# A change to a kernel

A Trainium2 kernel in raw Bass for eight cores. Each change is traced through the code before it is run; then its result is given, and at the end why.

## The inputs

From the reference program:

~~~python
kernel_name = 'mk_prb_d2_jaxref_r8_879a21'
~~~

The reference program's inputs, by name, type and shape, before any split over the cores:

~~~text
L0_attn_inputs: float32 [4, 512, 512]
L0_attn_conv_w: float32 [3, 512, 384]
L0_attn_conv_b: float32 [384]
L0_attn_wq: float32 [128, 16, 64]
L0_attn_bq: float32 [16, 64]
L0_attn_wk: float32 [128, 16, 64]
L0_attn_bk: float32 [16, 64]
L0_attn_wv: float32 [128, 16, 64]
L0_attn_bv: float32 [16, 64]
L0_attn_wo: float32 [16, 64, 128]
L0_attn_bo: float32 [128]
L0_attn_proj_w: float32 [128, 512]
L0_attn_proj_b: float32 [512]
L0_ffn_W_base: float32 [512, 512]
L0_ffn_b_base: float32 [512]
L0_ffn_W_router: float32 [8, 512]
L0_ffn_A_stack: float32 [8, 16, 512]
L0_ffn_B_stack: float32 [8, 512, 16]
L1_attn_wq: float32 [512, 512]
L1_attn_bq: float32 [512]
L1_attn_wk: float32 [512, 512]
L1_attn_bk: float32 [512]
L1_attn_wv: float32 [512, 512]
L1_attn_bv: float32 [512]
L1_attn_wl: float32 [512, 512]
L1_attn_bl: float32 [512]
L1_ffn_qweight_gu: uint32 [64, 2752]
L1_ffn_qzeros_gu: uint32 [4, 344]
L1_ffn_scales_gu: float32 [4, 2752]
L1_ffn_g_idx_gu: int32 [512]
L1_ffn_qweight_down: uint32 [172, 512]
L1_ffn_qzeros_down: uint32 [10, 64]
L1_ffn_scales_down: float32 [10, 512]
L1_ffn_g_idx_down: int32 [1376]
~~~

## The kernel

This version passes the check below. Parts that the changes do not touch are left out, as marked.

~~~python
import math
from contextlib import ExitStack
import concourse.bass as bass
from concourse import mybir
F32 = mybir.dt.float32
BF16 = mybir.dt.bfloat16
U32 = mybir.dt.uint32
U16 = mybir.dt.uint16
U8 = mybir.dt.uint8
I32 = mybir.dt.int32
ALU = mybir.AluOpType
ACT = mybir.ActivationFunctionType
AX_X = mybir.AxisListType.X
P = 128
CORES = 8
BATCH, SEQ, D = 4, 512, 512
L = BATCH * SEQ // CORES
HALVES = SEQ // L
NT = L // P
KD = D // P
EPS = 1e-5
TAPS = 3
LC = L + TAPS - 1
NTC = -(-LC // P)
W = 128
H0, DH0 = 16, 64
HG = 4
NHG = H0 // HG
NBLK = L // P
STEPS = NHG * NBLK
NPAIR = H0 * DH0 // P
# ... lines 32 to 39 left out
R_WK = R_WQ + H0 * DH0
R_WV = R_WK + H0 * DH0
R_AR = R_WV + H0 * DH0
R_BASE = R_AR + KD * AR
R_WO = R_BASE + KD * D
R_PROJ = R_WO + NPAIR * W
# ... lines 46 to 59 left out
NG = P // TPG
NCH = NT
# ... lines 62 to 65 left out
FT = -(-INTER // P)
NPACK = 8
G_GU, G_D = D // P, INTER // P
GU_COLS = 2 * FT * P
GU_ROW = GU_COLS + GU_COLS // NPACK
D_ROW = D + D // NPACK
N_INDEX = KD + FT
C_SHIFT, C_LOW, C_ONES, N_CONTROL = N_INDEX, N_INDEX + 1, N_INDEX + 2, N_INDEX + 3
B_CONV, B_Q, B_K, B_V, B_O, B_Q1, B_K1 = 0, 3, 11, 19, 27, 28, 32
N_BF = 36
def spread(ap, n):
    return ap.unsqueeze(2).broadcast_to([ap.shape[0], ap.shape[1], n])
# ... lines 78 to 105 left out
            offset += self.bytes_of(shape, dt)
        return made
def layer0(nc, ctx, at, ps, x, w_conv_in, w_rest_in, bias_f, proj_b, base_b, ident, ident_bf, causal, iota8,
           w1_in, gu_packed_in, d_packed_in, gu_table, d_table, index_in, keep):
    x1, idf, w_conv, xin, w1, gu, idx, w1_loaded, w, dpk, sh, bf = (keep[n] for n in "x1 idf w_conv xin w1 gu idx w1_loaded w_rest dpk sh bf".split())
    def sem(name):
        return ctx.enter_context(nc.semaphore(name))
# ... lines 113 to 119 stand in the diff
    idb = sb("idb", [P, P], BF16)
# ... lines 121 to 128 stand in the diff
    mv = sb("mv", [P, NTC, 2])
    veps = sb("veps", [P, NTC])
    rstd = sb("rstd", [P, NTC])
    mhalf = sb("mhalf", [P, NTC])
    rmx = sb("rmx", [P, NT])
    rp = sb("rp", [P, NT, NE])
    rs = sb("rs", [P, NT])
    top = sb("top", [P, NT, 8])
    topi = sb("topi", [P, NT, 8], U32)
    topf = sb("topf", [P, NT, 8])
# ... lines 139 to 155 stand in the diff
    st_done, ve_ready, rstd_ready, xn_ready = sem("st_done"), sem("ve_ready"), sem("rstd_ready"), sem("xn_ready")
# ... lines 157 to 163 stand in the diff
    av_done, o_ready, wo_done = sem("av_done"), sem("o_ready"), sem("wo_done")
    hT_full, hT_ready, a_ready = sem("hT_full"), sem("hT_ready"), sem("a_ready")
    res_ready, base_full, x1_ready, st1_done = sem("res_ready"), keep["base_full"], sem("x1_ready"), keep["st1_done"]
# ... lines 167 to 177 stand in the diff
    AHEAD = 2
    gi, shift_gu, low, ones = sh[:, 0:N_INDEX], *(sh[:, n:n + 1].bitcast(U32) for n in (C_SHIFT, C_LOW, C_ONES))
    def gu_turned(dve, k):
        z = gu[:, k, GU_COLS:GU_ROW].bitcast(U32)
        dve.wait_ge(gu_in[k], 16)
        dve.tensor_scalar(z, z, ones, None, ALU.bitwise_xor).then_inc(gu_z_turned, 1)
    def gu_split(dve, k):
        zv = gu[:, k, GU_COLS:GU_ROW].bitcast(U32).rearrange("p (b n) -> p b n", b=2 * FT)
        halves = zt[:, k % 2, :].rearrange("p (b h n) -> p b h n", b=2 * FT, h=2)
        dve.wait_ge(gu_z_turned, k + 1)
        if k >= 2:
            dve.wait_ge(gu_sum, k - 1)
        dve.tensor_scalar(halves[:, :, 0, :], zv, low, None, ALU.bitwise_and).then_inc(gu_z_split, 1)
        dve.tensor_scalar(halves[:, :, 1, :], zv, 4, low, ALU.logical_shift_right, ALU.bitwise_and).then_inc(gu_z_split, 1)
    def gu_summed(dve, k):
        dve.wait_ge(gu_nib, k + 1)
        dve.wait_ge(gu_z_split, 2 * k + 2)
        v = pk[:, k, :].bitcast(U16)
        dve.tensor_tensor(v, v, zt[:, k % 2, :].bitcast(U16), ALU.add).then_inc(gu_sum, 1)
    def gu_scaled(dve, k, half):
        c = slice(half * GU_COLS // 2, (half + 1) * GU_COLS // 2)
        dve.wait_ge(gu_sum, k + 1)
        v = gu[:, k, c]
        dve.scalar_tensor_tensor(v, pk[:, k, :].bitcast(U8)[:, c], 16.0, v, ALU.subtract, ALU.mult).then_inc(gu_made, 1)
    keep["gu_steps"] = (gu_turned, gu_split, gu_summed, gu_scaled)
# ... lines 203 to 219 stand in the diff
        sp.dma_start(io8[:], iota8).then_inc(const_in, 16)
        def rest(n):
            c = slice(*REST_LOADS[n])
            sp.dma_start(w[:, c], w_rest_in[:, c]).then_inc(rest_in[n], 16)
        for n in range(3):
            rest(n)
        rest(3)
# ... lines 227 to 233 stand in the diff
            sp.dma_start(w1[:, c], w1_in[:, c]).then_inc(w1_loaded[n], 16)
        sp.dma_start(x1[:], x[1:1 + L, :].rearrange("(t p) d -> p t d", p=P)).then_inc(res_in, 16)
        sp.dma_start(brow[:], bass.AP(proj_b.tensor, 0, [[0, P], [1, D]])).then_inc(brow_in, 16)
        sp.dma_start(brow2[:], bass.AP(base_b.tensor, 0, [[0, P], [1, D]])).then_inc(brow_in, 16)
        sp.dma_start(dpk[:].rearrange("p n c -> p (n c)"), d_packed_in).then_inc(keep["dpk_in"], 16)
    def on_pool(pool):
        def gather(k):
            pool.indirect_dma_start(gu[:, k, :], None, gu_table, bass.IndirectOffsetOnAxis(idx[:, k:k + 1], 0)).then_inc(gu_in[k], 16)
# ... lines 242 to 254 stand in the diff
            pv = prob[:, s % 3, :].rearrange("p (h k) -> p h k", h=HG)
            pool.tensor_tensor(pv, pv, spread(rsum[:, s % 3, :], P), ALU.mult).then_inc(prob_ready, 1)
            if s == S_RESIDUAL:
                pool.wait_ge(brow_in, 32)
                pool.tensor_tensor(brow[:], brow[:], brow2[:], ALU.add).then_inc(brow_ready, 1)
                pool.wait_ge(brow_ready, 1)
                pool.wait_ge(res_in, 16)
            if S_RESIDUAL <= s < S_RESIDUAL + NT:
                t = s - S_RESIDUAL
                pool.tensor_tensor(x1[:, t, :], x1[:, t, :], brow[:], ALU.add).then_inc(res_ready, 1)
        pool.wait_ge(v_full, NHG)
# ... lines 266 to 268 left out
        for n in range(D_FIRST, D_SECOND):
            pool.indirect_dma_start(keep["d"][:, n, :], None, d_table, bass.IndirectOffsetOnAxis(idx[:, KD + n:KD + n + 1], 0)).then_inc(keep["d_in"][n], 16)
    def on_act(act):
        def bias(col, r=slice(0, P)):
            return bf[r, col:col + 1]
        def queries(hg):
            act.wait_ge(q_full, hg + 1)
# ... lines 276 to 294 stand in the diff
            for hp in range(2):
                act.activation(o[:, 2 * hg + hp, :], ps[:, AV, hp * L:(hp + 1) * L], ACT.Identity,
                               bias=bias(B_V + 2 * hg + hp)).then_inc(o_ready, 1)
        for k in range(0, KD, 2):
            act.wait_ge(xt_done, k + 1)
            act.activation(xT[:, k, :], ps[:, XT + k, 0:LC], ACT.Copy).then_inc(xT_act, 1)
        act.wait_ge(const_in, 16 * N_CONST)
# ... lines 302 to 320 stand in the diff
                act.wait_ge(router_chain, 2)
                act.activation(rp[:], rp[:], ACT.Exp).then_inc(router_exp, 1)
            if s == STEPS:
                act.wait_ge(hT_full, 1)
                act.activation(hT[:], ps[:, mm_bank("hT"), 0:L], ACT.Copy).then_inc(hT_ready, 1)
        act.wait_ge(wo_done, 1)
        act.activation(a[:], ps[:, mm_bank("wo"), 0:L], ACT.Identity, bias=bias(B_O)).then_inc(a_ready, 1)
    def on_dve(dve):
        def norm():
# ... lines 330 to 332 left out
            dve.wait_ge(zeroed, 1)
# ... lines 334 to 338 left out
            dve.tensor_scalar(veps[:], mv[:, :, 1], EPS, None, ALU.add).then_inc(ve_ready, 1)
            dve.wait_ge(rstd_ready, 1)
            for t in range(NTC):
                v = xin[0:tile_rows(t), t, :]
                dve.tensor_scalar(v, v, mv[0:tile_rows(t), t, 0:1], rstd[0:tile_rows(t), t:t + 1], ALU.subtract, ALU.mult).then_inc(xn_ready, 1)
        def indices():
            def step(n, ins):
                ins.then_inc(index_chain, 1)
                dve.wait_ge(index_chain, n)
            dve.wait_ge(index_loaded, 16)
            step(1, dve.tensor_copy(gf[:], gi))
            parts = ((slice(0, KD), G_GU), (slice(KD, KD + FT), G_D))
            for c, g in parts:
                e = dve.tensor_scalar(gn[:, c], gf[:, c], 0.0, float(g), ALU.is_lt, ALU.mult)
            step(2, e)
            step(3, dve.tensor_tensor(gf[:], gf[:], gn[:], ALU.add))
            for c, g in parts:
# ... lines 356 to 371 stand in the diff
            dve.tensor_copy(vh[:, :, hg * n:(hg + 1) * n], ps[:, mm_bank("v", hg), :].rearrange("p (b n) -> p b n", b=NBLK)).then_inc(v_ready, 1)
        def chain(n, ins):
            ins.then_inc(router_chain, 1)
            dve.wait_ge(router_chain, n)
        def router_shift():
            dve.wait_ge(har_ready, 1)
            chain(1, dve.tensor_reduce(rmx[:], har[:, :, ER:AR], AX_X, ALU.max))
            chain(2, dve.tensor_tensor(rp[:], har[:, :, ER:AR], spread(rmx[:], NE), ALU.subtract))
        def router_probs():
            dve.wait_ge(router_exp, 1)
            chain(3, dve.tensor_reduce(rs[:], rp[:], AX_X, ALU.add))
            chain(4, dve.reciprocal(rs[:], rs[:]))
            chain(5, dve.tensor_tensor(rp[:], rp[:], spread(rs[:], NE), ALU.mult))
# ... lines 385 to 393 left out
        def router_share():
            dve.tensor_tensor(rs[:], top[:, :, 0], top[:, :, 1], ALU.add)
            chain(8, dve.tensor_copy(topf[:], topi[:]))
            chain(9, dve.reciprocal(rs[:], rs[:]))
            chain(10, dve.tensor_tensor(wsel[:], top[:, :, 0:2], spread(rs[:], 2), ALU.mult))
        def router_combine():
            iov = io8[:].rearrange("p (t e) -> p t e", t=NT)
            for j in range(2):
                e = dve.tensor_tensor(eq[:, j, :, :], iov, spread(topf[:, :, j], NE), ALU.is_equal)
            chain(11, e)
            for j in range(2):
                e = dve.tensor_tensor(eq[:, j, :, :], eq[:, j, :, :], spread(wsel[:, :, j], NE), ALU.mult)
            chain(12, e)
            chain(R_STEPS, dve.tensor_tensor(comb[:], eq[:, 0, :, :], eq[:, 1, :, :], ALU.add))
        def router_weigh():
            for t in range(NT):
                hv = har[:, t, 0:ER].rearrange("p (e r) -> p e r", e=NE)
                dve.scalar_tensor_tensor(hv, hv, LORA_SCALE, spread(comb[:, t, :], RANK), ALU.mult, ALU.mult).then_inc(comb_ready, 1)
# ... lines 412 to 422 stand in the diff
                dve.wait_ge(prob_ready, s - 2)
            dve.reciprocal(rsum[:, s % 3, :], sums[:, s % 3, :]).then_inc(rsum_ready, 1)
        def probT_copy(s):
            dve.wait_ge(tr_full, s + 1)
# ... lines 427 to 447 stand in the diff
                probT_copy(s - 2)
            if s % NBLK == 1 and s // NBLK + AHEAD < NHG:
                values(s // NBLK + AHEAD)
# ... lines 451 to 457 stand in the diff
                gu_summed(dve, S_PREPARED[s])
            if s in S_SCALED:
                gu_scaled(dve, *S_SCALED[s])
        for t in range(NT):
            dve.wait_ge(base_full, t + 1)
            dve.wait_ge(res_ready, NT)
            dve.tensor_tensor(x1[:, t, :], ps[:, BASE + t, :], x1[:, t, :], ALU.add).then_inc(x1_ready, 1)
# ... lines 465 to 470 left out
            dve.tensor_scalar(keep["veps1"][:, t:t + 1], keep["mv1"][:, t, 1:2], EPS, None, ALU.add).then_inc(keep["ve1_ready"], 1)
    def on_pe(pe):
# ... lines 473 to 479 left out
        def convolution():
            for j in range(TAPS):
                for k in range(KD):
# ... lines 483 to 489 left out
                    for m in range(3):
                        last = pe.matmul(ps[:, CONV[m], 0:L], w_conv[:, c + m * W:c + (m + 1) * W], xT[:, k, j:j + L], start=first, stop=end)
                        if end:
                            last.then_inc(conv_full, 1)
        def project_q(hg):
            if hg == 0:
                pe.wait_ge(conv_ready, 1)
                pe.wait_ge(rest_in[0], 16)
# ... lines 498 to 505 stand in the diff
            last.then_inc(q_full, 1)
        def project_k(hg):
            if hg == 0:
                pe.wait_ge(conv_ready, 2)
                pe.wait_ge(rest_in[1], 16)
            elif hg == 1:
                pe.wait_ge(har_ready, 1)
            else:
                pe.wait_ge(v_ready, hg)
            for hp in range(2):
                c = R_WK + (2 * hg + hp) * P
                last = pe.matmul(ps[:, mm_bank("k", hg), hp * L:(hp + 1) * L], w[:, c:c + P], conv[:, 1, :], start=True, stop=True)
            last.then_inc(k_full, 1)
        def project_v(hg):
            pe.wait_ge(q_ready, 2 * hg + 2)
            if hg == 0:
                pe.wait_ge(conv_ready, 3)
                pe.wait_ge(rest_in[2], 16)
            n = HG * DH0
            for b in range(NBLK):
                last = pe.matmul(ps[:, mm_bank("v", hg), b * n:(b + 1) * n], conv[:, 2, b * P:(b + 1) * P],
                                 w[:, R_WV + hg * n:R_WV + (hg + 1) * n], start=True, stop=True)
            last.then_inc(v_full, 1)
# ... lines 529 to 536 stand in the diff
                    last = pe.matmul(ps[:, mm_bank("ar"), t * AR:(t + 1) * AR], xT[:, k, tokens(t)], w[:, R_AR + k * AR:R_AR + (k + 1) * AR],
# ... lines 538 to 543 stand in the diff
            if t == NT - 1:
                last.then_inc(base_read, 1)
        def scores(s):
# ... lines 547 to 561 stand in the diff
            if s >= 1:
                pe.wait_ge(probT_ready, s)
            for h in range(HG):
                last = pe.transpose(ps[:, PT, h * P:(h + 1) * P], prob[:, s % 3, h * P:(h + 1) * P], idf[:])
            last.then_inc(tr_full, 1)
        def weighted(s):
            hg, b = s // NBLK, s % NBLK
            pe.wait_ge(probT_ready, s + 1)
            if b == 0:
                pe.wait_ge(v_ready, hg + 1)
                if hg > 0:
                    pe.wait_ge(o_ready, 2 * hg)
            for h in range(HG):
                r, c = DH0 * (h % 2), h // 2 * L + b * P
                last = pe.matmul(ps[r:r + DH0, AV, c:c + P], vh[:, b, (hg * HG + h) * DH0:(hg * HG + h + 1) * DH0],
                                 probT[:, s % 2, h * P:(h + 1) * P], start=True, stop=True, skip_group_check=True)
            last.then_inc(av_done, 1)
        def out_proj(hg):
            pe.wait_ge(o_ready, 2 * hg + 2)
            if hg == 0:
                pe.wait_ge(v_ready, NHG)
                pe.wait_ge(rest_in[5], 16)
            for hp in range(2):
                n = 2 * hg + hp
                last = pe.matmul(ps[:, mm_bank("wo"), 0:L], w[:, R_WO + n * W:R_WO + (n + 1) * W], o[:, n, :], start=(n == 0), stop=(n == NPAIR - 1), skip_group_check=True)
            if hg == NHG - 1:
# ... lines 588 to 595 stand in the diff
        pe.wait_ge(ident_in, 16)
        transposes_in()
        convolution()
        project_q(0)
        project_k(0)
        project_v(0)
        project_ar()
        project_q(1)
# ... lines 604 to 633 stand in the diff
            pe.matmul(ps[:, BASE + t, :], a[:, t * P:(t + 1) * P], w[:, R_PROJ:R_PROJ + D], start=False, stop=True, skip_group_check=True).then_inc(base_full, 1)
    return on_sync, on_pool, on_act, on_dve, on_pe
def layer1(nc, ctx, at, ps, bias_f, bv1, d_table, qk_dram, out, keep):
    x1, idf, w1, gu, d, idx, mv, w1_loaded, dpk, sh, bf = (keep[n] for n in "x1 idf w1 gu d idx mv1 w1_loaded dpk sh bf".split())
    def sem(name):
        return ctx.enter_context(nc.semaphore(name))
    sb = at.small
# ... lines 641 to 644 left out
    th, gs, h = at.row(at.w1 + 2 * third, (("th", [P, 2, L], F32), ("gs", [P, 2, L], F32), ("h", [P, NH, L], F32)))
    vb, xT, xn, qb, kb, vp3, qk3 = at.row(at.stage, (
        ("vb", [P, NCH, NG, 2, TPG, 2, DH1], BF16), ("xT1", [P, KD, L], F32), ("xn1", [P, NT, D], F32),
        ("qb", [KS, H1, L], BF16), ("kb", [KS, H1, L], BF16), ("vp3", [P, NCH, NG, 3, DH1], BF16), ("qk3", [P, NQK, 3, L], BF16)))
# ... lines 649 to 652 left out
    rf = at("rf", [P, 2, L], F32, at.rest + 4 * FT * D_ROW)
    bvb = at("bvb", [P, D], F32, at.stage + STAGE - 4 * D)
    mx, sm, rs = at.row(at.stage + 32768 + 4096, (("mx1", [P, NCH, NG], F32), ("sm1", [P, NCH, NG], F32), ("rs1", [P, NCH, NG], F32)))
    veps = keep["veps1"]
    rstd = sb("rstd1", [P, NT])
    mhalf = sb("mhalf1", [P, NT])
    MM, ACC, SC, OUT = 0, 2, 4, 6
    TR, XT = SC, SC
    carry = carrier_of(nc, ctx, "carrier1")
    const_in, qk_in, out_out = sem("const1_in"), sem("qk_in"), sem("out_out")
    qk_out = [sem("q_out"), sem("k_out")]
# ... lines 664 to 669 left out
    s_ = {n: sem(n) for n in names.split()}
# ... lines 671 to 675 left out
    shift, low, ones = (sh[:, n:n + 1].bitcast(U32) for n in (C_SHIFT, C_LOW, C_ONES))
# ... lines 677 to 679 left out
    def on_sync(sp):
        sp.dma_start(bvb[:], bass.AP(bv1.tensor, 0, [[0, P], [1, D]])).then_inc(const_in, 16)
        for u in range(NQK):
            sp.wait_ge(s_["lo_ready"], u + 1)
            sp.dma_start(qk_dram[u // NQ, u % NQ].rearrange("w p t -> p w t"), qk3[:, u, :, :]).then_inc(qk_out[u // NQ], 16)
            if u % NQ == NQ - 1:
                n, dst, parts = ((0, qb, QPARTS), (1, kb, KPARTS))[u // NQ]
                sp.wait_ge(qk_out[n], 16 * NQ)
                for place, part in enumerate(parts):
                    src = bass.AP(qk_dram.tensor, (n * NQ * 3 + part) * P * L, [[HPT * L, DH1], [3 * P * L, NQ], [1, HPT * L]])
                    own = dst[place:KS:len(parts), :, :].rearrange("p (u h) t -> p u (h t)", h=HPT)
                    sp.dma_start(own, src).then_inc(qk_in, 16)
        for t in range(NT):
            sp.wait_ge(s_["y_done"], t + 1)
            sp.dma_start(out[t * P:(t + 1) * P, :], x1[:, t, :]).then_inc(out_out, 16)
        sp.wait_ge(out_out, 16 * NT)
    def on_pool(pool):
# ... lines 697 to 707 left out
        def normalise(c):
            pool.wait_ge(s_["rs_ready"], c + 1)
            pool.tensor_tensor(S[:, c, :, :], S[:, c, :, :], spread(rs[:, c, :], H1), ALU.mult).then_inc(s_["p_ready"], 1)
# ... lines 711 to 713 left out
        def context(c):
            pool.wait_ge(s_["ct_ready"], c + 1)
            v = x1[:, c, :].rearrange("p (h d) -> p h d", d=DH1)
            pool.tensor_tensor(v, v, ct[:, 0, :, :].rearrange("p d h -> p h d"), ALU.add).then_inc(s_["x1c_ready"], 1)
# ... lines 718 to 725 left out
        for u in range(NQK):
            last_qk(u)
            g = slice(u % NQ * (NG // NQ), (u % NQ + 1) * (NG // NQ))
# ... lines 729 to 732 left out
        after = {3: (normalise, 0), 4: (normalise, 1), 5: (last_part, 0), 6: (last_part, 1), 9: (context, 0), 10: (context, 1)}
        for f, c in ((normalise, 0), (normalise, 1), (last_part, 0), (last_part, 1), (context, 0), (context, 1)):
            f(c)
    def on_act(act):
        def qk_parts(u):
            act.wait_ge(s_["qk_full"], u + 1)
            act.activation(qk3[:, u, 0, :], ps[:, MM + u % 2, 0:L], ACT.Identity, bias=bf[:, B_Q1 + u:B_Q1 + u + 1]).then_inc(s_["hi_ready"], 1)
# ... lines 740 to 747 left out
        def place_l(c):
            act.wait_ge(s_["vl_ready"], c + 1)
            act.wait_ge(s_["zeroed1"], NQK)
            for q in range(TPG):
                r = slice(32 * q, 32 * q + 32)
                last = act.activation(vb[r, c, :, 1, q, 0, :], vp3[r, c, :, 2, :], ACT.Copy)
            last.then_inc(s_["v_l_placed"], 1)
        def exps(c):
            act.wait_ge(s_["sub_ready"], 2 * c + 2)
            v = S[:, c, :, :].rearrange("p g t -> p (g t)")
            act.activation(v, v, ACT.Exp, scale=DH1 ** -0.5).then_inc(s_["exp_ready"], 1)
# ... lines 759 to 772 left out
        def gate_tanh(m):
# ... lines 774 to 776 left out
            act.activation(th[:, m % 2, :], ps[:, MM + m % 2, 0:L], ACT.Tanh, scale=0.5).then_inc(s_["th_done"], 1)
        for k in range(0, KD, 2):
            act.wait_ge(s_["xt_done1"], k + 1)
            act.activation(by_place(xT[:, k, :]), by_token(ps[:, XT + k, 0:L]), ACT.Copy).then_inc(s_["xT_act1"], 1)
# ... lines 781 to 788 left out
        at = {3: ((exps, 0),), 4: ((exps, 1),), 5: ((prob_hi, 0), (prob_mid, 0)), 6: ((prob_hi, 1), (prob_mid, 1)), 7: ((o_copy, 0),), 8: ((o_copy, 1),)}
# ... lines 790 to 794 left out
    def on_dve(dve):
        def norm():
            for t in range(NT):
                dve.wait_ge(s_["rstd_ready1"], t + 1)
                dve.tensor_scalar(xn[:, t, :].rearrange("p (b r) -> p b r", b=NPACK), x1[:, t, :].rearrange("p (r b) -> p b r", b=NPACK),
                                  mv[:, t, 0:1], rstd[:, t:t + 1], ALU.subtract, ALU.mult).then_inc(s_["xn_ready1"], 1)
        def rest(u):
# ... lines 802 to 804 left out
            dve.scalar_tensor_tensor(rf[:, u % 2, :], ps[:, MM + u % 2, 0:L], bf[:, B_Q1 + u:B_Q1 + u + 1], qk3[:, u, 0, :], ALU.add, ALU.subtract).then_inc(s_["r_ready"], 1)
        def value_rows(c):
            dve.wait_ge(const_in, 16)
            dve.wait_ge(s_["v_full1"], c + 1)
            dve.tensor_tensor(yf[:, c, :], ps[:, MM + c % 2, :], bvb[:], ALU.add).then_inc(s_["y_ready"], 1)
            dve.wait_ge(s_["y_ready"], c + 1)
            dve.transpose(vT[:, c, :], yf[:, c, :]).then_inc(s_["vT_ready"], 1)
        def place_hm(c):
            dve.wait_ge(s_["vm_ready"], c + 1)
            dve.wait_ge(s_["zeroed1"], NQK)
            for q in range(TPG):
                r = slice(32 * q, 32 * q + 32)
                last = dve.tensor_copy(vb[r, c, :, 0, q, :, :], vp3[r, c, :, 0:2, :])
            last.then_inc(s_["v_hm_placed"], 1)
        def max_sub(c):
            dve.wait_ge(s_["sc_full1"], c + 1)
            for hf in range(2):
                g = slice(hf * HB, (hf + 1) * HB)
                v = ps[:, SC + hf, :].rearrange("p (g t) -> p g t", t=H1)
                dve.tensor_reduce(mx[:, c, g], v, AX_X, ALU.max).then_inc(s_["mx_ready1"], 1)
            for hf in range(2):
                g = slice(hf * HB, (hf + 1) * HB)
                v = ps[:, SC + hf, :].rearrange("p (g t) -> p g t", t=H1)
                dve.wait_ge(s_["mx_ready1"], 2 * c + 2)
                dve.tensor_tensor(S[:, c, g, :], v, spread(mx[:, c, g], H1), ALU.subtract).then_inc(s_["sub_ready"], 1)
        def sums(c):
            dve.wait_ge(s_["exp_ready"], c + 1)
            dve.tensor_reduce(sm[:, c, :], S[:, c, :, :], AX_X, ALU.add).then_inc(s_["sum_ready"], 1)
# ... lines 833 to 840 left out
        def fold(c):
# ... lines 842 to 844 left out
            for hf in range(2):
                v = ps[:, TR + hf, :].rearrange("p (n w d) -> p n d w", w=2, d=DH1)
                dve.tensor_reduce(cx[:, hf * HB:(hf + 1) * HB, :], v, AX_X, ALU.add).then_inc(s_["cx_ready"], 1)
# ... lines 848 to 851 left out
        def d_nibbles():
            dve.wait_ge(keep["dpk_in"], 16)
            v = dpk[:].rearrange("p n c -> p (n c)")
            dve.tensor_scalar(v, v, shift, low, ALU.logical_shift_right, ALU.bitwise_and).then_inc(s_["d_nib"], 1)
        def d_prepared():
            for n in range(FT):
                dve.wait_ge(d_in[n], 16)
            z, half = d[:, :, D:D_ROW].bitcast(U32), D // NPACK
# ... lines 860 to 862 left out
            dve.tensor_scalar(dzt[:, :, 0:half], z, low, None, ALU.bitwise_and).then_inc(s_["d_z_split"], 1)
            dve.tensor_scalar(dzt[:, :, half:2 * half], z, 4, low, ALU.logical_shift_right, ALU.bitwise_and).then_inc(s_["d_z_split"], 1)
# ... lines 865 to 867 left out
            dve.tensor_tensor(v, v, dzt[:].rearrange("p n c -> p (n c)").bitcast(U16), ALU.add).then_inc(s_["d_sum"], 1)
        def d_scaled(n):
            dve.wait_ge(s_["d_sum"], 1)
            v = d[:, n, 0:D]
            dve.scalar_tensor_tensor(v, dpk[:, n, :].bitcast(U8), 16.0, v, ALU.subtract, ALU.mult).then_inc(s_["d_made"], 1)
        def gated(m):
            b = m % 2
            dve.wait_ge(s_["th_done"], m + 1)
            dve.scalar_tensor_tensor(gs[:, b, :], th[:, b, :], 1.0, ps[:, MM + b, 0:L], ALU.add, ALU.mult).then_inc(s_["gs_done"], 1)
# ... lines 877 to 879 left out
            dve.tensor_tensor(by_token(h[:, m % NH, :]), by_place(gs[:, b, :]), by_place(ps[:, MM + b, L:2 * L]), ALU.mult).then_inc(s_["h_ready"], 1)
        norm()
        for k in range(1, KD, 2):
            dve.wait_ge(s_["xt_done1"], k + 1)
            dve.tensor_copy(by_place(xT[:, k, :]), by_token(ps[:, XT + k, 0:L])).then_inc(s_["xT_dve1"], 1)
# ... lines 885 to 899 left out
        before = {3: ((max_sub, 0),), 4: ((sums, 0), (max_sub, 1)), 5: ((turn, 0), (sums, 1), (prob_rest, 0)), 6: ((turn, 1), (prob_rest, 1))}
        after = {8: ((fold, 0),), 9: ((fold, 1),)}
# ... lines 902 to 910 left out
        for t in range(NT):
# ... lines 912 to 914 left out
            dve.scalar_tensor_tensor(v, ps[:, ACC + t, :].rearrange("p (b i) -> p b i", b=2), 0.5, v, ALU.mult, ALU.add).then_inc(s_["y_done"], 1)
    def on_pe(pe):
# ... lines 917 to 922 left out
        def project_qk(u):
# ... lines 924 to 927 left out
            for k in range(KD):
# ... lines 929 to 932 left out
                last = pe.matmul(ps[:, MM + u % 2, 0:L], w1[:, c:c + P], xT[:, k, :], start=(k == 0), stop=(k == KD - 1))
            last.then_inc(s_["qk_full"], 1)
        def project_v(c):
            pe.wait_ge(w1_loaded[2], 16)
            pe.wait_ge(s_["r_ready"], NQK - 1 + c)
            for k in range(KD):
                n = (2 * KD + k) * D
                last = pe.matmul(ps[:, MM + c % 2, :], xT[:, k, c * P:(c + 1) * P], w1[:, n:n + D], start=(k == 0), stop=(k == KD - 1))
            last.then_inc(s_["v_full1"], 1)
        def scores(c):
            pe.wait_ge(qk_in, 16 * (len(QPARTS) + len(KPARTS)))
            if c > 0:
                pe.wait_ge(s_["sub_ready"], 2 * c)
            for g in range(NG):
                for q in range(TPG):
                    t = c * P + NG * q + g
                    col = (g % HB) * H1
                    last = pe.matmul(ps[32 * q:32 * q + 32, SC + g // HB, col:col + H1], qb[:, :, t], kb[:, :, t],
                                     start=True, stop=True, skip_group_check=True)
            last.then_inc(s_["sc_full1"], 1)
        def weighted(c):
            pe.wait_ge(s_["pl_ready"], c + 1)
            pe.wait_ge(s_["v_hm_placed"], c + 1)
            pe.wait_ge(s_["v_l_placed"], c + 1)
            if c > 0:
                pe.wait_ge(s_["o_ready1"], 2 * c)
            for g in range(NG):
                out_g = ps[:, OUT + g // HB, (g % HB) * H1:(g % HB + 1) * H1]
                p3 = [pp[:, c, n, g * H1:(g + 1) * H1] for n in range(3)]
                v_hm, v_l0 = (vb[:, c, g, n, :, :, :].rearrange("p q w d -> p (q w d)") for n in range(2))
                for n in range(3):
                    pe.matmul(out_g, v_hm, p3[n], start=(n == 0), stop=False, skip_group_check=True)
                last = pe.matmul(out_g, v_l0, p3[0], start=False, stop=True, skip_group_check=True)
            last.then_inc(s_["av_done1"], 1)
# ... lines 967 to 1011 left out
def block_kernel(nc, x, w_conv_in, w_rest_in, bias_f, proj_b, base_b, w1_in, bv1, gu_packed_in, gu_table, d_packed_in, d_table, index_in,
                 ident, ident_bf, causal, iota8, out):
    qk_dram = nc.dram_tensor("qk_dram", [2, NQ, 3, P, L], BF16, kind="Internal").ap()
    with ExitStack() as ctx:
        at = Sbuf(nc)
# ... lines 1017 to 1019 left out
        at.w1 = at.room(4 * N_W1)
        keep["w_conv"], keep["xin"] = at.row(at.w1, (("w_conv", [P, N_CONV], F32), ("xin", [P, NTC, D], F32)))
        keep["w1"] = at("w1", [P, N_W1], F32, at.w1)
        at.rest = at.room(max(4 * N_REST, 4 * FT * (D_ROW + D // 4)))
        keep["w_rest"], keep["d"] = at("w_rest", [P, N_REST], F32, at.rest), at("d", [P, FT, D_ROW], F32, at.rest)
        at.stage = at.room(STAGE)
        keep["d_in"] = [ctx.enter_context(nc.semaphore(f"d_in{n}")) for n in range(FT)]
        keep["w1_loaded"] = [ctx.enter_context(nc.semaphore(f"w1_loaded{n}")) for n in range(3)]
        for n in ("gu_made", "dpk_in", "base_full", "st1_done", "ve1_ready"):
            keep[n] = ctx.enter_context(nc.semaphore(n))
        ps = ctx.enter_context(nc.psum_tensor("ps", [P, 8, 512], F32))
# ... lines 1031 to 1070 left out
def kernel(**inputs):
# ... lines 1072 to 1093 left out
    index = np.concatenate([a["L1_ffn_g_idx_gu"][by_nibble], padded(a["L1_ffn_g_idx_down"], 0)[rows]]).reshape(-1, P).T
    index = np.concatenate([index, control], 1).astype(np.int32)
# ... lines 1096 to 1120 left out
~~~

## The check

Each version is built for the chip and then run in the instruction-level simulator with its race detector on. The run must end, and the outputs must be finite and agree with the reference within bounds. A version can fail by a data race, a semaphore race, a deadlock, NaN or inf, wrong values, a read of memory that it has not written, or a refusal by the build. The simulator fills memory that was never written with NaN and refuses most reads of bytes that still belong to an earlier tile.

## Change 1, to the kernel above

~~~diff
--- before.py
+++ after.py
@@ -113,7 +113,7 @@
     sb = at.small
     pk, zt = at.row(at.stage + KEYS_AT, (("pk", [P, KD, GU_COLS // 4], U32), ("zt", [P, 2, GU_COLS // 4], U32)))
     xT, conv, kh, prob, probT, qh, vh, a, har, hT, brow = at.row(at.stage, (
-        ("xT", [P, KD, LC], F32), ("conv", [P, 3, L], F32), ("kh", [P, NPAIR, 2, L], F32), ("prob", [P, 3, HG * P], F32),
+        ("xT", [P, KD, LC], F32), ("conv", [P, 3, L], F32), ("kh", [P, NPAIR, L], F32), ("prob", [P, 3, HG * P], F32),
         ("probT", [P, 2, HG * P], F32), ("qh", [P, NPAIR, L], F32), ("vh", [P, NBLK, H0 * DH0], F32), ("a", [P, L], F32),
         ("har", [P, NT, AR], F32), ("hT", [P, L], F32), ("brow", [P, D], F32)))
     o, brow2, neg = at.row(at.stage + KEYS_AT + 6 * GU_COLS, (("o", [P, NPAIR, L], F32), ("brow2", [P, D], F32), ("neg", [P, HG * P], BF16)))
@@ -121,8 +121,8 @@
     io8 = sb("io8", [P, NT * NE])
     gf = sb("gf", [P, N_INDEX])
     gn = sb("gn", [P, N_INDEX])
-    mx = sb("mx", [P, 3, HG])
-    nmx = sb("nmx", [P, 3, HG])
+    mx = sb("mx", [P, 3, 2, HG // 2])
+    nmx = sb("nmx", [P, 3, 2, HG // 2])
     sums = sb("sums", [P, 3, HG])
     rsum = sb("rsum", [P, 3, HG])
     stats = sb("stats", [P, NTC, 6])
@@ -139,17 +139,18 @@
     wsel = sb("wsel", [P, NT, 2])
     eq = sb("eq", [P, 2, NT, NE])
     comb = sb("comb", [P, NT, NE])
-    MM, SC, PT, AV, BASE = 0, 2, 4, 5, 6
-    CONV = (MM, MM + 1, BASE)
+    MM, SC, PT, AV = 0, 2, 6, 7
+    BASE = SC
+    CONV = (MM, MM + 1, PT)
     XT = SC
     carry = carrier_of(nc, ctx, "carrier")
     const_in, brow_in, ident_in, index_loaded = (sem(n) for n in "const_in brow_in ident_in index_loaded".split())
     conv_in = [sem(f"conv_in{n}") for n in range(N_CONV_LOADS)]
     rest_in = [sem(f"rest_in{n}") for n in range(len(REST_LOADS))]
     x_in = [sem(f"x_in{t}") for t in range(NTC)]
-    res_in, packed_in = sem("res_in"), sem("packed_in")
+    res_in, packed_in = sem("res_in"), [sem(f"packed_in{k}") for k in range(KD)]
     gu_in = [sem(f"gu_in{k}") for k in range(KD)]
-    zeroed, kh_zeroed, mhalf_set, brow_ready = sem("zeroed"), sem("kh_zeroed"), sem("mhalf_set"), sem("brow_ready")
+    zeroed, mhalf_set, brow_ready = sem("zeroed"), sem("mhalf_set"), sem("brow_ready")
     index_chain, index_ready, gu_nib, gu_z_turned, gu_z_split, gu_sum = (
         sem(n) for n in "index_chain index_ready gu_nib gu_z_turned gu_z_split gu_sum".split())
     gu_made, base_read = keep["gu_made"], sem("base_read")
@@ -157,7 +158,7 @@
     xt_done, xT_act, xT_dve = sem("xt_done"), sem("xT_act"), sem("xT_dve")
     conv_full, conv_ready = sem("conv_full"), sem("conv_ready")
     q_full, k_full, v_full, ar_full = sem("q_full"), sem("k_full"), sem("v_full"), sem("ar_full")
-    q_ready, k_even_ready, k_odd_ready, v_ready, har_ready = sem("q_ready"), sem("k_even_ready"), sem("k_odd_ready"), sem("v_ready"), sem("har_ready")
+    q_ready, k_ready, v_ready, har_ready = sem("q_ready"), sem("k_ready"), sem("v_ready"), sem("har_ready")
     router_exp, router_chain, comb_ready = sem("router_exp"), sem("router_chain"), sem("comb_ready")
     sc_full, mx_ready, nmx_ready, exp_done = sem("sc_full"), sem("mx_ready"), sem("nmx_ready"), sem("exp_done")
     rsum_ready, prob_ready, tr_full, probT_ready = sem("rsum_ready"), sem("prob_ready"), sem("tr_full"), sem("probT_ready")
@@ -167,11 +168,11 @@
     N_CONST = 4
     S_ROUTER = (1, 2, 3, 4, 5, 6)
     R_STEPS = 13
-    S_BASE = (5, 7)
     I_STEPS = 4
-    S_NIBBLES = 1
-    S_PREPARED = {2: 0, 4: 1, 6: 2}
-    S_SCALED = {2: (0, 0), 3: (0, 1), 4: (1, 0), 5: (1, 1), 6: (2, 0), 7: (2, 1)}
+    EARLY, S_NIBBLES = 2, 2
+    S_PREPARED = {3: 2}
+    S_SCALED = {4: (2, 0), 5: (2, 1)}
+    GATHER_AFTER = {2: 3, 3: 4}
     S_RESIDUAL = 4
     D_FIRST = 4 * R_AR // (4 * D_ROW)
     D_SECOND = 4 * R_WO // (4 * D_ROW)
@@ -203,17 +204,23 @@
     def mm_bank(use, hg=0):
         n = {"q": 3 * hg + (hg > 0), "k": 3 * hg + 1 + (hg > 0), "v": 3 * hg + 2 + (hg > 0), "ar": 3, "hT": 3 * NHG + 1, "wo": 3 * NHG + 2}[use]
         return MM + n % 2
+    def score(s, h):
+        return ps[:, SC + s % 2 * 2 + h % 2, h // 2 * P:(h // 2 + 1) * P]
     def tile_rows(t):
         return min(P, LC - t * P)
     def on_sync(sp):
+        def packed(k):
+            sp.dma_start(pk[:, k, :], gu_packed_in[:, k * GU_COLS // 4:(k + 1) * GU_COLS // 4]).then_inc(packed_in[k], 16)
+        sp.dma_start(sh[:], index_in).then_inc(index_loaded, 16)
         for t in range(NTC):
             sp.dma_start(xin[0:tile_rows(t), t, :], x[t * P:t * P + tile_rows(t), :]).then_inc(x_in[t], 16)
         sp.dma_start(idf[:], ident).then_inc(ident_in, 16)
         sp.dma_start(w_conv[:, 0:CONV_LOAD], w_conv_in[:, 0:CONV_LOAD]).then_inc(conv_in[0], 16)
-        sp.dma_start(sh[:], index_in).then_inc(index_loaded, 16)
         for n in range(1, N_CONV_LOADS):
             c = slice(n * CONV_LOAD, (n + 1) * CONV_LOAD)
             sp.dma_start(w_conv[:, c], w_conv_in[:, c]).then_inc(conv_in[n], 16)
+            if n <= EARLY:
+                packed(n - 1)
         sp.dma_start(bf[:], bias_f).then_inc(const_in, 16)
         sp.dma_start(idb[:], ident_bf).then_inc(const_in, 16)
         sp.dma_start(neg[:], causal).then_inc(const_in, 16)
@@ -227,7 +234,8 @@
         rest(4)
         rest(5)
         rest(6)
-        sp.dma_start(pk[:].rearrange("p k c -> p (k c)"), gu_packed_in).then_inc(packed_in, 16)
+        for k in range(EARLY, KD):
+            packed(k)
         sp.wait_ge(conv_full, 3)
         for n in range(3):
             c = slice(n * KD * D, (n + 1) * KD * D)
@@ -242,13 +250,12 @@
         pool.memset(mv[:], 0.0).then_inc(zeroed, 1)
         pool.memset(mhalf[:], -0.5).then_inc(mhalf_set, 1)
         pool.wait_ge(mhalf_set, 1)
-        for half in range(2):
-            pool.memset(kh[half * DH0:(half + 1) * DH0, :, 1 - half, :], 0.0).then_inc(kh_zeroed, 1)
-            pool.wait_ge(kh_zeroed, half + 1)
         pool.wait_ge(ve_ready, 1)
         pool.tensor_tensor(rstd[:], veps[:], mhalf[:], ALU.pow).then_inc(rstd_ready, 1)
         pool.wait_ge(index_ready, 1)
         for k in range(KD):
+            if k in GATHER_AFTER:
+                pool.wait_ge(rest_in[GATHER_AFTER[k]], 16)
             gather(k)
         for s in range(STEPS):
             pool.wait_ge(rsum_ready, s + 1)
@@ -276,19 +283,13 @@
             for hp in range(2):
                 act.activation(qh[:, 2 * hg + hp, :], ps[:, mm_bank("q", hg), hp * L:(hp + 1) * L], ACT.Identity,
                                bias=bias(B_Q + 2 * hg + hp)).then_inc(q_ready, 1)
-        def even_keys(hg):
-            act.wait_ge(k_full, hg + 1)
-            r = slice(0, DH0)
-            for hp in range(2):
-                act.activation(kh[r, 2 * hg + hp, 0, :], ps[r, mm_bank("k", hg), hp * L:(hp + 1) * L], ACT.Identity,
-                               bias=bias(B_K + 2 * hg + hp, r)).then_inc(k_even_ready, 1)
         def exps(s):
             act.wait_ge(nmx_ready, s + 1)
             if s >= 3:
                 act.wait_ge(tr_full, s - 2)
             for h in range(HG):
-                e = act.activation(prob[:, s % 3, h * P:(h + 1) * P], ps[:, SC + s % 2, h * P:(h + 1) * P], ACT.Exp,
-                                   bias=nmx[:, s % 3, h:h + 1], scale=DH0 ** -0.5, accum_out=sums[:, s % 3, h:h + 1])
+                e = act.activation(prob[:, s % 3, h * P:(h + 1) * P], score(s, h), ACT.Exp,
+                                   bias=nmx[:, s % 3, h % 2, h // 2:h // 2 + 1], scale=DH0 ** -0.5, accum_out=sums[:, s % 3, h:h + 1])
             e.then_inc(exp_done, 1)
         def outputs(hg):
             act.wait_ge(av_done, NBLK * (hg + 1))
@@ -302,19 +303,15 @@
         for m in range(3):
             act.wait_ge(conv_full, m + 1)
             act.activation(conv[:, m, :], ps[:, CONV[m], 0:L], ACT.Identity, bias=bias(B_CONV + m)).then_inc(conv_ready, 1)
-        act.wait_ge(kh_zeroed, 2)
         queries(0)
-        even_keys(0)
         act.wait_ge(ar_full, 1)
         act.activation(har[:], ps[:, mm_bank("ar"), 0:NT * AR].rearrange("p (t n) -> p t n", t=NT), ACT.Copy).then_inc(har_ready, 1)
         queries(1)
-        even_keys(1)
         for s in range(STEPS + 3):
             if s < STEPS:
                 exps(s)
             if s % NBLK == 0 and s // NBLK + AHEAD < NHG:
                 queries(s // NBLK + AHEAD)
-                even_keys(s // NBLK + AHEAD)
             if s % NBLK == 0 and s >= 4:
                 outputs((s - 4) // NBLK)
             if s == S_ROUTER[0] + 1:
@@ -356,16 +353,13 @@
                 e = dve.tensor_scalar(gf[:, c], gf[:, c], 0.0, float(g - 1), ALU.max, ALU.min)
             step(I_STEPS, e)
             dve.tensor_copy(idx[:], gf[:]).then_inc(index_ready, 1)
-        def gu_nibbles():
-            dve.wait_ge(packed_in, 16)
-            for k in range(KD):
-                dve.tensor_scalar(pk[:, k, :], pk[:, k, :], shift_gu, low, ALU.logical_shift_right, ALU.bitwise_and).then_inc(gu_nib, 1)
-        def odd_keys(hg):
+        def gu_nibbles(k):
+            dve.wait_ge(packed_in[k], 16)
+            dve.tensor_scalar(pk[:, k, :], pk[:, k, :], shift_gu, low, ALU.logical_shift_right, ALU.bitwise_and).then_inc(gu_nib, 1)
+        def keys(hg):
             dve.wait_ge(k_full, hg + 1)
-            r = slice(DH0, P)
-            for hp in range(2):
-                dve.tensor_scalar(kh[r, 2 * hg + hp, 1, :], ps[r, mm_bank("k", hg), hp * L:(hp + 1) * L],
-                                  bf[r, B_K + 2 * hg + hp:B_K + 2 * hg + hp + 1], None, ALU.add).then_inc(k_odd_ready, 1)
+            dve.tensor_tensor(kh[:, 2 * hg:2 * hg + 2, :], ps[:, mm_bank("k", hg), :].rearrange("p (n t) -> p n t", n=2),
+                              spread(bf[:, B_K + 2 * hg:B_K + 2 * hg + 2], L), ALU.add).then_inc(k_ready, 1)
         def values(hg):
             dve.wait_ge(v_full, hg + 1)
             n = HG * DH0
@@ -412,11 +406,12 @@
         ROUTER = (router_shift, router_probs, router_top, router_share, router_combine, router_weigh)
         def maxes(s):
             dve.wait_ge(sc_full, s + 1)
-            dve.tensor_reduce(mx[:, s % 3, :], ps[:, SC + s % 2, :].rearrange("p (h k) -> p h k", h=HG), AX_X, ALU.max).then_inc(mx_ready, 1)
+            v = ps[:, SC + s % 2 * 2:SC + s % 2 * 2 + 2, 0:2 * P].rearrange("p e (n k) -> p e n k", n=HG // 2)
+            dve.tensor_reduce(mx[:, s % 3], v, AX_X, ALU.max).then_inc(mx_ready, 1)
             dve.wait_ge(mx_ready, s + 1)
             if s >= 3:
                 dve.wait_ge(exp_done, s - 2)
-            dve.tensor_scalar(nmx[:, s % 3, :], mx[:, s % 3, :], -DH0 ** -0.5, None, ALU.mult).then_inc(nmx_ready, 1)
+            dve.tensor_scalar(nmx[:, s % 3], mx[:, s % 3], -DH0 ** -0.5, None, ALU.mult).then_inc(nmx_ready, 1)
         def recips(s):
             dve.wait_ge(exp_done, s + 1)
             if s >= 3:
@@ -427,21 +422,27 @@
             if s >= 2:
                 dve.wait_ge(av_done, s - 1)
             dve.tensor_copy(probT[:, s % 2, :], ps[:, PT, :]).then_inc(probT_ready, 1)
+        indices()
         norm()
         for k in range(1, KD, 2):
             dve.wait_ge(xt_done, k + 1)
             dve.tensor_copy(xT[:, k, :], ps[:, XT + k, 0:LC]).then_inc(xT_dve, 1)
-        indices()
+        for k in range(EARLY):
+            gu_nibbles(k)
+            gu_turned(dve, k)
+            gu_split(dve, k)
+            gu_summed(dve, k)
+            for half in range(2):
+                gu_scaled(dve, k, half)
         dve.wait_ge(const_in, 16 * N_CONST)
-        dve.wait_ge(kh_zeroed, 2)
         for hg in range(AHEAD):
-            odd_keys(hg)
+            keys(hg)
             values(hg)
         for s in range(STEPS + 3):
             if s < STEPS:
                 maxes(s)
             if s % NBLK == 0 and s // NBLK + AHEAD < NHG:
-                odd_keys(s // NBLK + AHEAD)
+                keys(s // NBLK + AHEAD)
             if 1 <= s <= STEPS:
                 recips(s - 1)
             if 2 <= s < STEPS + 2:
@@ -451,7 +452,8 @@
             if s in S_ROUTER:
                 ROUTER[S_ROUTER.index(s)]()
             if s == S_NIBBLES:
-                gu_nibbles()
+                for k in range(EARLY, KD):
+                    gu_nibbles(k)
             if s in S_PREPARED:
                 gu_turned(dve, S_PREPARED[s])
                 gu_split(dve, S_PREPARED[s])
@@ -498,8 +500,7 @@
             elif hg == 1:
                 pe.wait_ge(v_ready, 1)
             else:
-                pe.wait_ge(k_even_ready, 2 * hg)
-                pe.wait_ge(k_odd_ready, 2 * hg)
+                pe.wait_ge(k_ready, hg)
             for hp in range(2):
                 c = R_WQ + (2 * hg + hp) * P
                 last = pe.matmul(ps[:, mm_bank("q", hg), hp * L:(hp + 1) * L], w[:, c:c + P], conv[:, 0, :], start=True, stop=True)
@@ -529,8 +530,7 @@
         def tokens(t):
             return slice(1 + t * P, 1 + (t + 1) * P)
         def project_ar():
-            pe.wait_ge(k_even_ready, 2)
-            pe.wait_ge(k_odd_ready, 2)
+            pe.wait_ge(k_ready, 1)
             pe.wait_ge(rest_in[3], 16)
             for t in range(NT):
                 for k in range(KD):
@@ -538,6 +538,7 @@
                                      start=(k == 0), stop=(k == KD - 1))
             last.then_inc(ar_full, 1)
         def base(t):
+            pe.wait_ge(exp_done, STEPS - 1)
             pe.wait_ge(rest_in[4], 16)
             for k in range(KD):
                 last = pe.matmul(ps[:, BASE + t, :], xT[:, k, tokens(t)], w[:, R_BASE + k * D:R_BASE + (k + 1) * D], start=(k == 0), stop=False, skip_group_check=True)
@@ -547,15 +548,14 @@
             hg, b = s // NBLK, s % NBLK
             if b == 0:
                 pe.wait_ge(q_ready, 2 * hg + 2)
-                pe.wait_ge(k_even_ready, 2 * hg + 2)
-                pe.wait_ge(k_odd_ready, 2 * hg + 2)
+                pe.wait_ge(k_ready, hg + 1)
             if s >= 2:
                 pe.wait_ge(exp_done, s - 1)
-            bank = ps[:, SC + s % 2, :]
-            pe.matmul(bank, idb[:], neg[:], start=True, stop=False, skip_group_check=True)
-            for hp in range(2):
-                last = pe.matmul(bank[:, hp * 2 * P:(hp + 1) * 2 * P], qh[:, 2 * hg + hp, b * P:(b + 1) * P],
-                                 kh[:, 2 * hg + hp, :, b * P:(b + 1) * P], start=False, stop=(hp == 1), skip_group_check=True)
+            for e in range(2):
+                pe.matmul(ps[:, SC + s % 2 * 2 + e, 0:2 * P], idb[:], neg[:, 0:2 * P], start=True, stop=False, skip_group_check=True)
+            for h in range(HG):
+                r, n = slice(DH0 * (h % 2), DH0 * (h % 2) + DH0), 2 * hg + h // 2
+                last = pe.matmul(score(s, h), qh[r, n, b * P:(b + 1) * P], kh[r, n, b * P:(b + 1) * P], start=False, stop=(h >= HG - 2), skip_group_check=True)
             last.then_inc(sc_full, 1)
         def transposes(s):
             pe.wait_ge(prob_ready, s + 1)
@@ -588,8 +588,7 @@
                 last.then_inc(wo_done, 1)
         def adapters_turned():
             pe.wait_ge(comb_ready, NT)
-            pe.wait_ge(k_even_ready, 2 * NHG)
-            pe.wait_ge(k_odd_ready, 2 * NHG)
+            pe.wait_ge(k_ready, NHG)
             for t in range(NT):
                 last = pe.transpose(ps[:, mm_bank("hT"), t * P:(t + 1) * P], har[:, t, 0:ER], idf[:])
             last.then_inc(hT_full, 1)
@@ -604,30 +603,32 @@
         project_k(1)
         project_v(1)
         pe.wait_ge(const_in, 16 * N_CONST)
-        for s in range(STEPS + 3):
-            if s < STEPS:
-                scores(s)
+        for s in range(STEPS):
+            scores(s)
             if s % NBLK == 0 and s // NBLK + AHEAD < NHG:
                 project_q(s // NBLK + AHEAD)
                 project_k(s // NBLK + AHEAD)
             if s % NBLK == 1 and s // NBLK + AHEAD < NHG:
                 project_v(s // NBLK + AHEAD)
-            if s in S_BASE:
-                base(S_BASE.index(s))
-            if s == STEPS:
-                adapters_turned()
-                out_proj(0)
-                out_proj(1)
-            if s == STEPS + 1:
-                out_proj(2)
-            if 2 <= s < STEPS + 2:
+            if 2 <= s:
                 transposes(s - 2)
             if 3 <= s:
                 weighted(s - 3)
+        adapters_turned()
+        out_proj(0)
+        out_proj(1)
+        weighted(STEPS - 3)
+        base(0)
+        transposes(STEPS - 2)
+        out_proj(2)
+        base(1)
+        weighted(STEPS - 2)
+        transposes(STEPS - 1)
         pe.wait_ge(hT_ready, 1)
         pe.wait_ge(rest_in[6], 16)
         for t in range(NT):
             pe.matmul(ps[:, BASE + t, :], hT[:, t * P:(t + 1) * P], w[:, R_B:R_B + D], start=False, stop=False, skip_group_check=True)
+        weighted(STEPS - 1)
         out_proj(NHG - 1)
         pe.wait_ge(a_ready, 1)
         for t in range(NT):
~~~

### Trace

1. Hunks in order.
 - `kh` loses its halves axis: [P, NPAIR, L].
 - `mx`, `nmx` become [P, 3, 2, 2].
 - Banks: SC 2-5, PT 6, AV 7, BASE 2-3, third CONV bank 6.
 - `packed_in` becomes one semaphore per k; `kh_zeroed` goes; `k_even_ready`/`k_odd_ready` become `k_ready`.
 - Schedule tables change; `score(s, h)` is added.
 - Sync: index DMA first, `packed(0)`, `packed(1)` among the conv loads, the rest later.
 - Pool: zeroing of `kh` removed, gathers 2 and 3 gated on `rest_in`.
 - ACT: `even_keys` removed, `exps` reads `score`.
 - DVE: `indices()` first, k=0,1 unpacked before the steps, `keys` replaces `odd_keys`, `maxes` reads two banks.
 - PE: `scores` per head with K=64, `base` moved behind the loop, tail reordered.

2. Space. `kh` falls from 16384 to 8192 bytes, so later tiles of that row move down and none grows. `pk` is 4·GU_COLS bytes and `zt` 2·GU_COLS, and `o` starts at KEYS_AT + 6·GU_COLS, so these stay disjoint. KEYS_AT is on a left-out line. Before the change the `pk` DMA was issued with no wait, and the row is now shorter. Does layer 1 overwrite a shifted tile too soon? The printed layer-1 compute writes there (`xn`, `xT`) follow `x1`, which follows `base_full`; that is incremented by the last PE matmuls, and TensorE matmuls complete in program order, as the Trainium skill's TensorE page states. `vh` and `probT` have been read by then. The zeroing of `vb` stands on left-out lines.

3. Is every byte of `kh` now written before it is read? `keys(hg)` writes `kh[:, 2 * hg:2 * hg + 2, :]`, all 128 partitions, [P,2,256], from a bank viewed as [P,2,256] plus `spread(bf[...], L)`, also [P,2,256]. There is one PSUM input and one SBUF input. hg = 0, 1 run before the steps, hg = 2 and 3 at s = 0 and 2. `scores` waits `k_ready, hg + 1` at b = 0. There is no padding left to zero, so the memset and its waits go together. `bf` is covered by `dve.wait_ge(const_in, 16 * N_CONST)` directly before `keys(0)`.

4. Scores, s = 0: banks 2 and 3. Each receives the mask over 256 columns with start=True, then h = 0 goes to bank 2 cols 0-127, h = 1 to bank 3 cols 0-127, h = 2 to bank 2 cols 128-255, h = 3 to bank 3 cols 128-255. Stop falls on h = 2 and 3. Do row tiles meet in one bank? Even heads use rows 0-63 and only the even bank, odd heads rows 64-127 and only the odd bank. The PSUM page warns of two different row tiles of one tiling mode in one bank; the assignment avoids that. The mask uses all rows, before either. First-matmul clearing happens once per bank, ahead of both heads. `qh[r, n]` and `kh[r, n]` share r and n = 2·hg + h//2, the layout `weighted` assumes by `DH0 * (h % 2)`.

5. Index agreement. `maxes` reduces [P, e, n, k] to `mx[:, s % 3]` with head 2n + e. `exps` takes `nmx[:, s % 3, h % 2, h // 2:h // 2 + 1]`, so h = 2 reads e = 0, n = 1. These match; `sums` and `prob` keep h order.

6. Bank reuse. scores(2) returns to banks 2-3 behind `exp_done, 1`; exps(0) itself follows maxes(0) through `nmx_ready`. scores(7) uses 4-5 and waits exp_done 6. Before step 0, XT held 2-5; q_ready and k_ready come after the convolution, which consumes `xT`. CONV[2] = 6 is PT: transposes(0) comes after project_v(0), which waits `conv_ready, 3`. BASE 2-3 was last used by scores(6); `pe.wait_ge(exp_done, STEPS - 1)` is 7, meaning exps(6) finished. That is exactly the needed count.

7. MM banks under the new semaphore. q(2) is n = 7, bank 1, behind k(1): k_ready 2. q(3), n = 10, bank 0, follows k(2): k_ready 3. project_ar, n = 3, follows k(0): k_ready 1. hT, n = 13, follows k(3): k_ready NHG = 4. k(2) and v(2) keep their v_ready and q_ready waits.

8. Early unpacking. Could DVE block for ever on `gu_in[0]`? Pool needs `ve_ready` (from `norm`, earlier on DVE) and `index_ready` (from `indices`, earlier still, waiting only on the first sync DMA). Gathers 0 and 1 then issue ungated; 2 and 3 wait rest_in[3] and [4], whose DMAs sync issues before its first wait, conv_full. `packed(0)` and `packed(1)` need N_CONV_LOADS of at least 3; that constant is on a left-out line. Counts: gu_nib reaches 2 early and 4 at s = 2; `gu_summed` of k = 2 at s = 3 needs 3. gu_split(2) needs gu_sum 1, already 2. gu_z_split needs 2, 4, 6 in turn. `shift_gu`, `low` and `ones` lie in `sh`, waited for inside `indices`.

9. Does the PE tail cycle with DVE or ACT? At loop s = 7: transposes(5) needs prob_ready 6 and probT_ready 5; weighted(4) needs o_ready 4, from outputs(1) on ACT at s = 6 after av_done 4, which weighted(3) gave at PE s = 6. Tail: adapters_turned needs comb_ready 2, from DVE s = 6. weighted(5) needs probT_ready 6, made at DVE s = 7 from tr_full 6 and av_done 4. transposes(6) needs prob_ready 7. out_proj(2) needs o_ready 6: ACT s = 8 after av_done 6, just given. weighted(6) needs probT_ready 7, which needs tr_full 7 and av_done 5. transposes(7) needs prob_ready 8 and probT_ready 7. hT_ready comes from ACT s = 8 after outputs(2). weighted(7) needs probT_ready 8: tr_full 8, av_done 6. out_proj(3) needs o_ready 8, ACT s = 10. Every wait has an earlier producer.

10. Base accumulation. base(0) starts bank 2, base(1) bank 3; the hT and `a` matmuls add with start=False and nothing else starts those banks meanwhile. Pool's later gather of `d` over the base weights should hang on `base_read`, still incremented in base(1); the wait itself is on a left-out line. DVE reads BASE + 0 while PE writes BASE + 1: separate banks. Layer 1's ACC, banks 2-3, can be written only after `x1` was formed from them.

11. Removed names: the printed lines hold no remaining use of `kh_zeroed`, `k_even_ready`, `k_odd_ready` or `S_BASE`. Semaphores rise by one net.

12. Weighing: nothing found fails. The riskiest access is base(0) writing bank 2, shared with the scores, closed by `pe.wait_ge(exp_done, STEPS - 1)`; next is K=64 accumulation after the mask, closed by the per-parity banks of `score`. The remaining doubt lies in left-out constants. The forecast is a pass.

Verdict before the run: it passes the check (chance of passing: 86 in 100).

### Result

The version passed the check. It also gave the right result on a Trainium2 chip.

## Why change 1 passed

A near version failed with a data race:

~~~text
PsumBankConflict: PSUM bank conflict (core 0): PE WRITE(ps) and the earlier PE WRITE(ps) both use PSUM bank 2, partitions 0-31, and nothing orders them: the earlier instruction is PE instruction #70 and engine PE is only synchronized with PE instructions through #64. PSUM collision: two Tensor Engine matmuls from different row tiles (stationary operands at SBUF partitions 0 and 64, tiling mode 64x128) write the same PSUM bank quadrant (partitions 0-127 and 0-127) without ordering. The PE array runs different row tiles of one tiling mode concurrently; on trn2 this is NRT error 1004 (PSUM_COLLISION) at 4 or more fp32 columns per matmul and silently wrong sums at 1-2 columns.
[cut]
~~~

From that version to this one (the hunks that bear on the fault; 6 others are left out):

~~~diff
--- before.py
+++ after.py
@@ -140,6 +140,7 @@
     eq = sb("eq", [P, 2, NT, NE])
     comb = sb("comb", [P, NT, NE])
-    MM, SC, PT, AV, BASE = 0, 2, 4, 5, 6
-    CONV = (MM, MM + 1, BASE)
+    MM, SC, PT, AV = 0, 2, 6, 7
+    BASE = SC
+    CONV = (MM, MM + 1, PT)
     XT = SC
     carry = carrier_of(nc, ctx, "carrier")
@@ -205,4 +205,6 @@
         n = {"q": 3 * hg + (hg > 0), "k": 3 * hg + 1 + (hg > 0), "v": 3 * hg + 2 + (hg > 0), "ar": 3, "hT": 3 * NHG + 1, "wo": 3 * NHG + 2}[use]
         return MM + n % 2
+    def score(s, h):
+        return ps[:, SC + s % 2 * 2 + h % 2, h // 2 * P:(h // 2 + 1) * P]
     def tile_rows(t):
         return min(P, LC - t * P)
@@ -536,4 +539,5 @@
             last.then_inc(ar_full, 1)
         def base(t):
+            pe.wait_ge(exp_done, STEPS - 1)
             pe.wait_ge(rest_in[4], 16)
             for k in range(KD):
@@ -548,9 +552,9 @@
             if s >= 2:
                 pe.wait_ge(exp_done, s - 1)
-            bank = ps[:, SC + s % 2, :]
-            pe.matmul(bank, idb[:], neg[:], start=True, stop=False, skip_group_check=True)
+            for e in range(2):
+                pe.matmul(ps[:, SC + s % 2 * 2 + e, 0:2 * P], idb[:], neg[:, 0:2 * P], start=True, stop=False, skip_group_check=True)
             for h in range(HG):
                 r, n = slice(DH0 * (h % 2), DH0 * (h % 2) + DH0), 2 * hg + h // 2
-                last = pe.matmul(bank[:, h * P:(h + 1) * P], qh[r, n, b * P:(b + 1) * P], kh[r, n, b * P:(b + 1) * P], start=False, stop=(h == HG - 1), skip_group_check=True)
+                last = pe.matmul(score(s, h), qh[r, n, b * P:(b + 1) * P], kh[r, n, b * P:(b + 1) * P], start=False, stop=(h >= HG - 2), skip_group_check=True)
             last.then_inc(sc_full, 1)
         def transposes(s):
~~~

The easiest place to break is the per-head scores. Each head now uses a 64-row operand, `r = slice(DH0 * (h % 2), DH0 * (h % 2) + DH0)`, so neighbouring matmuls are row tiles at partitions 0 and 64. The PSUM page's rule, repeated by the message, is that different row tiles must not use one bank at the same time; PE queue order does not separate them.

`score(s, h)` adds `h % 2` to the bank. For s = 0, heads 0 and 2 (rows 0-63) use bank 2, and heads 1 and 3 (rows 64-127) use bank 3. The mask matmul spans all rows of each bank and precedes both heads.

The near version wrote every head into `bank = ps[:, SC + s % 2, :]`. Its message names bank 2, operands at partitions 0 and 64, and nothing ordering them past PE #64. The colliding pair is likely two neighbouring heads of one score step.

Four score banks, 2-5, leave none for a separate `BASE`, hence `BASE = SC`. `pe.wait_ge(exp_done, STEPS - 1)` waits for 7, so exps(6), the last reader of banks 2-3, is done before base(0) restarts bank 2. The simulator passed this version, and a separate chip run gave the right result.

The trace in hindsight. Step 4 decided it: the bank parity of `score` matches the row tile. Step 6 closed the second risk, with 7 recounted for `exp_done`. One wording is false: step 8 says `indices` is "waiting only on the first sync DMA"; it also waits on its own `index_chain`, values 1 to 4, each raised by the DVE step just before, so no cycle follows. Step 12 ranks base(0) above the K=64 row tiles, but the run that failed was of the row tiles. Steps 2, 8 and 10 leaned on left-out lines: `KEYS_AT`, the layer 1 zeroing, `N_CONV_LOADS` and the `base_read` wait. The pass settles these doubts for this build under the check.

To carry over. When a full-height matmul is split into matmuls on different 64-row slices, check that different row tiles of one tiling mode never write the same PSUM bank quadrant without ordering. If the extra banks are taken from another use, check that its first write waits for their last reader.
